# A change to a kernel

A Trainium2 kernel in raw Bass. Each change is traced through the code before it is run; then its result is given, and at the end why.

## The inputs

From the reference program:

~~~python
kernel_name = 'mk_adj_preln_d4_adj_r2_2ba728'
~~~

The reference program's inputs, by name, type and shape:

~~~text
x: float32 [4096, 128]
adj: float32 [4096, 4096]
L0_gnn_W_in: float32 [128, 128]
L0_gnn_W_out: float32 [128, 128]
L1_gnn_W: float32 [128, 128]
L1_gnn_b: float32 [128]
L2_gnn_W: float32 [128, 128]
L2_gnn_b: float32 [128]
L3_gnn_W: float32 [128, 128]
L3_gnn_b: float32 [128]
~~~

## The kernel

This version passes the check below.

~~~python
from contextlib import ExitStack
import concourse.bass as bass
from concourse import mybir
F32 = mybir.dt.float32
F32R = mybir.dt.float32r
ALU = mybir.AluOpType
ACT = mybir.ActivationFunctionType
AX_X = mybir.AxisListType.X
P = 128
EPS = 1e-5
def build_gnn_stack(nc, x, adj, adj_t, w_in, w_out, w1, b1, w2, b2, w3, b3, out):
    NB, D = x.shape[1], x.shape[2]
    assert D == P and NB == 32
    GB = 4
    GW = GB * P
    CB = 2 * GB
    CW = CB * P
    NG = NB // CB
    NQ = NB // GB
    NS = NB
    SWEEPS = 4
    TAIL = 4
    RING = 6
    RING0 = 8
    RAWS = 10
    RAWS1 = 14
    S0 = 2 * NG * NB
    LO_BEHIND = 3
    ctx = ExitStack()
    with ctx:
        def sb(name, shape, dt=F32):
            return ctx.enter_context(nc.sbuf_tensor(name, shape, dt))
        def sem(name):
            return ctx.enter_context(nc.semaphore(name))
        x_sb = sb("x_sb", [P, NB, D])
        h_hi = [sb(f"h_hi{i}", [P, NB, D], F32R) for i in range(2)]
        h_lo = [sb(f"h_lo{i}", [P, NB, D], F32R) for i in range(2)]
        raw = sb("raw", [P, RAWS, CW])
        a_hi = sb("a_hi", [P, RING, CW], F32R)
        a_lo = sb("a_lo", [P, RING, CW], F32R)
        acc = sb("acc", [P, 2, NG - 1, CW])
        prod_t = sb("prod_t", [P, 2, GW])
        w_sb = sb("w_sb", [P, 5, D])
        b_sb = sb("b_sb", [P, 3, D])
        ident = sb("ident", [P, P])
        deg_part = sb("deg_part", [P, 2, NB, NG])
        deg = sb("deg", [P, 4, 2, CB])
        deg_sum = sb("deg_sum", [P, NB])
        inv = sb("inv", [P, 2, CB])
        d_isqrt = sb("d_isqrt", [P, NB])
        zt = sb("zt", [P, GW])
        act_raw = sb("act_raw", [P, GW])
        stats = sb("stats", [P, GB, 6])
        mv = sb("mv", [P, GB, 2])
        std = sb("std", [P, GB])
        rstd = sb("rstd", [P, GB])
        lnscale = sb("lnscale", [P, GB])
        lnbias = sb("lnbias", [P, GB])
        table_warm = sb("table_warm", [P, 1])
        eps_sb = sb("eps_sb", [P, 1])
        minus_half = sb("minus_half", [P, 1])
        newton = sb("newton", [P, 3, GB])
        banks = [ctx.enter_context(nc.psum_tensor(f"bank{i}", [P, GW], F32)) for i in range(8)]
        run_ps = (banks[0:2], banks[2:4], banks[4:6])
        z_ps = banks[6:8]
        quarter_ps = (z_ps[1], banks[0])
        stats0 = zt[:, 0:6 * NB].rearrange("p (b s) -> p b s", s=6)
        mv0 = zt[:, 256:256 + 2 * NB].rearrange("p (b s) -> p b s", s=2)
        std0, rstd0, bias0 = (zt[:, 384 + i * NB:384 + (i + 1) * NB] for i in range(3))
        x_in = [sem(f"x_in{i}") for i in range(NG + 2)]
        const_in = sem("const_in")
        ident_made = sem("ident_made")
        eps_made = sem("eps_made")
        tile_in = [sem(f"tile_in{i}") for i in range(RAWS1)]
        stats0_ready = sem("stats0_ready")
        mv0_ready = sem("mv0_ready")
        std0_ready = sem("std0_ready")
        rstd0_ready = sem("rstd0_ready")
        bias0_ready = sem("bias0_ready")
        sub_hi = sem("sub_hi")
        sub_lo = sem("sub_lo")
        hi_used = sem("hi_used")
        sub_used = sem("sub_used")
        part_copied = sem("part_copied")
        part_added = sem("part_added")
        prod_ready = sem("prod_ready")
        tail_ready = sem("tail_ready")
        z_ready = sem("z_ready")
        z_free = sem("z_free")
        zt_ready = sem("zt_ready")
        silu_ready = sem("silu_ready")
        scaled_ready = sem("scaled_ready")
        x_upd = sem("x_upd")
        stats_ready = sem("stats_ready")
        mv_ready = sem("mv_ready")
        std_ready = sem("std_ready")
        rstd_ready = sem("rstd_ready")
        newton_done = sem("newton_done")
        lnscale_ready = sem("lnscale_ready")
        lnbias_ready = sem("lnbias_ready")
        act_ready = sem("act_ready")
        h_hi_ready = sem("h_hi_ready")
        h_ready = sem("h_ready")
        deg_step = sem("deg_step")
        dsq_ready = sem("dsq_ready")
        plus_ready = sem("plus_ready")
        out_done = sem("out_done")
        runs = []
        seq = []
        step_end = []
        run_end = []
        for i in range(CB):
            for d in range(1, NG):
                seq.append((d - 1, 0, d, i, i == 0, i == CB - 1))
                if i == CB - 1:
                    runs.append((0, d, 0))
                    run_end.append(len(seq) - 1)
        for b in range(NG):
            for kind in range(1 if b == 0 else 0, 2):
                for d in range(b + 1, NG):
                    runs.append((kind, d, b))
                    seq += [(len(runs) - 1, kind, d, b * CB + i, i == 0, i == CB - 1) for i in range(CB)]
                    run_end.append(len(seq) - 1)
            runs += [(0, b, b), (1, b, b)]
            for c in range(b, NG):
                for kind in range(2):
                    seq += [(len(runs) - 2 + kind, kind, b, c * CB + i, c == b and i == 0, c == NG - 1 and i == CB - 1)
                            for i in range(CB)]
            run_end += [len(seq) - 1 - CB, len(seq) - 1]
            step_end.append(len(seq) - 1)
        assert len(seq) == S0
        def run_of(kind, b):
            return runs.index((kind, b, b))
        def run_banks(r):
            return z_ps if r == 3 else run_ps[r % 3 if r < 3 else (r - 1) % 3]
        def run_prior(r):
            return None if r <= 3 else r - 4 if r <= 6 else r - 3
        def drained(r):
            first = sum(b == 0 for _, _, b in runs[:r + 1])
            return 2 * first, 2 * (r + 1 - first)
        order = {1: [(g, k0, k0 + CB) for g in range(3) for k0 in (0, CB)] + [(g, k0, k0 + CB) for k0 in (2 * CB, 3 * CB)
                                                                            for g in range(3)] + [(3, 0, NB)]}
        for sweep in (2, 3, 4):
            order[sweep] = [(0, 0, 3 * CB), (1, 0, 3 * CB), (0, 3 * CB, NB), (1, 3 * CB, NB), (2, 0, NB), (3, 0, NB)]
        pair_of = {(1, 0): 1, (1, 1): 2, (1, 2): 0, (1, 3): 1}
        for sweep in (2, 3, 4):
            for g in range(NG):
                pair_of[sweep, g] = (sweep + g) % 3
        passes = []
        for sweep in range(1, SWEEPS + 1):
            for g, k0, k1 in order[sweep]:
                passes += [(sweep, g, k) for k in range(k0, k1)]
        assert len(passes) == SWEEPS * NG * NS
        n_of = {what: S0 + i for i, what in enumerate(passes)}
        bank_before = {}
        for sweep in range(1, SWEEPS + 1):
            for g in range(NG):
                starts = [what for what in passes if what[2] == 0 and pair_of[what[:2]] == pair_of[sweep, g]
                          and n_of[what] < n_of[sweep, g, 0]]
                bank_before[sweep, g] = starts[-1][:2] if starts else None
        substeps = [(adj if kind else adj_t, d, k) for _, kind, d, k, _, _ in seq]
        substeps += [(adj_t, g, k) for _, g, k in passes]
        raw_place = [n % RAWS if n < S0 else (n - S0) % RAWS1 for n in range(len(substeps))]
        sub_place = [n % RING0 if n < S0 else (n - S0) % RING for n in range(len(substeps))]
        raw_before, sub_before, landed = [], [], []
        raw_last, sub_last, transfers = {}, {}, [0] * RAWS1
        for n in range(len(substeps)):
            raw_before.append(raw_last.get(raw_place[n]))
            raw_last[raw_place[n]] = n
            sub_before.append(sub_last.get(sub_place[n]))
            sub_last[sub_place[n]] = n
            transfers[raw_place[n]] += 16
            landed.append(transfers[raw_place[n]])
        def sub_raw(n):
            i = raw_place[n]
            return raw[:, i, :] if i < RAWS else acc[:, (i - RAWS) % 2, (i - RAWS) // 2, :]
        def partial(kind, d, half):
            return prod_t[:, half, :] if d == 0 else acc[:, kind, d - 1, half * GW:(half + 1) * GW]
        def split(ring, features, n):
            i = sub_place[n]
            if i < RING:
                return ring[:, i, :]
            k = CB * (i - RING + 2)
            return features[:, k:k + CB, :].rearrange("p b f -> p (b f)")
        def sub_hi_of(n):
            return split(a_hi, h_hi[1], n)
        def sub_lo_of(n):
            return split(a_lo, h_lo[1], n)
        PLUS_AHEAD = 5
        plus_cols = {}
        plus_n = {}
        for n, (sweep, g, k) in enumerate(passes, S0):
            if sweep >= 3 and k // CB == g:
                plus_n[n] = len(plus_cols)
                plus_cols[n] = slice(k % CB * P, (k % CB + 1) * P)
        NORMED = 4
        FIRST = [(b, b + GB // 2) for b in range(0, CB, GB // 2)] + [(GB * q, GB * q + GB) for q in range(2, NQ)]
        def split_n(sweep, q):
            return len(FIRST) + sweep * NQ + q
        LN_BEFORE = {0: 0, 2: NQ, 3: 2 * NQ}
        SET_OF = {-1: 0, 0: 1, 1: 0, 2: 1, 3: 0}
        W_OF = {1: 2, 2: 2, 3: 3, 4: 4}
        B_OF = {1: 0, 2: 0, 3: 1, 4: 2}
        def z_row(b, half):
            return 4 * b + half
        def z_col(b, half):
            return 4 * b + 2 + half
        def z_of(sweep, q):
            return 16 + (sweep - 1) * NQ + q
        def prod_of(sweep, q):
            return (sweep - 1) * NQ + q
        slot = {}
        for q in range(NQ):
            slot[1, q] = n_of[1, 0, NB - 1] + 1 + 7 * q if q < NQ - 2 else n_of[2, 0, 0] + 10 * (q - NQ + 2)
            for sweep in (2, 3):
                slot[sweep, q] = n_of[sweep, 0, NB - 1] + 1 + 14 * q
            if q < NQ - 2:
                slot[4, q] = n_of[4, 0, NB - 1] + 1 + 10 * q
        def places(at):
            return {slot[sweep, q] + at[sweep]: (sweep, q) for sweep, q in slot if sweep in at}
        PASS_WEIGHTS = places({1: 1, 2: 1, 3: 1, 4: 1})
        PASS_PROD = places({1: 3, 2: 3, 3: 3, 4: 3})
        PASS_Z = places({1: 5, 2: 5, 3: 6, 4: 5})
        PASS_SILU = places({1: 8, 2: 7})
        PASS_SCALE = places({3: 5})
        PASS_STATS = places({2: 8, 3: 8})
        PASS_STD = places({3: 12})
        PASS_AFFINE = places({2: 11, 3: 13})
        PASS_HI = places({1: 8, 2: 15, 3: 17})
        PASS_LO = places({1: 9, 2: 16, 3: 18})
        DRAIN = {run_end[r] + (4 + r if r < 3 else 7, 7, 4, 4)[runs[r][2]] + half: (r, half)
                 for r in range(len(runs)) for half in range(2)}
        assert len(DRAIN) == 2 * len(runs)
        ROW_WEIGHTS, ROW_ADD = {}, {}
        COL_WEIGHTS, COL_ADD = {}, {}
        DEGREES = {step_end[b] + (9, 9, 6, 8)[b]: b for b in range(NG)}
        for b in range(NG):
            for half in range(2):
                ROW_WEIGHTS[step_end[b] + (2, 2, 2, 9)[b] + 2 * half] = (b, half)
                ROW_ADD[step_end[b] + (11, 11, 7, 14)[b] + (2, 2, 2, 4)[b] * half] = (b, half)
                COL_WEIGHTS[step_end[b] + (16, 16, 12, 20)[b] + 2 * half] = (b, half)
                COL_ADD[step_end[b] + (25, 25, 17, 26)[b] + (2, 2, 4, 6)[b] * half] = (b, half)
        STATS = {step_end[b] + at: 2 * b + half for b, half, at in
                 ((0, 0, 30), (0, 1, 50), (1, 0, 29), (1, 1, 38), (2, 0, 25), (2, 1, 35), (3, 0, 38), (3, 1, 50))}
        STD = {step_end[b] + at: 2 * b + half for b, half, at in
               ((0, 0, 35), (0, 1, 55), (1, 0, 33), (1, 1, 42), (2, 0, 29), (2, 1, 39), (3, 0, 42), (3, 1, 54))}
        AFFINE = {step_end[b] + at: 2 * b + half for b, half, at in
                  ((0, 0, 36), (0, 1, 56), (1, 0, 34), (1, 1, 43), (2, 0, 30), (2, 1, 40), (3, 0, 43), (3, 1, 55))}
        RELU = {step_end[b] + at: 2 * b + half for b, half, at in
                ((0, 0, 40), (0, 1, 60), (1, 0, 37), (1, 1, 46), (2, 0, 33), (2, 1, 43), (3, 0, 46), (3, 1, 58))}
        LO = {step_end[b] + at: 2 * b + half for b, half, at in
              ((0, 0, 41), (0, 1, 61), (1, 0, 38), (1, 1, 47), (2, 0, 34), (2, 1, 44), (3, 0, 47), (3, 1, 59))}
        DSQ = (S0 + 64, S0 + 67, S0 + 70)
        FIRST_STATS = {1: 1, 4: 2, 7: 3, 24: 4, 36: 5, 50: 6, 64: 7, 77: 8, 90: 9}
        FIRST_STD = {2: 1, 6: 2, 9: 3, 28: 4, 40: 5, 54: 6, 68: 7, 81: 8, 94: 9}
        FIRST_RSTD = {2: 1, 5: 2, 8: 3}
        FIRST_AFFINE = {29: 4, 41: 5, 55: 6, 69: 7, 82: 8, 95: 9}
        FIRST_HI = {4: 1, 10: 2, 14: 3}
        FIRST_RELU = {32: 4, 44: 5, 58: 6, 71: 7, 84: 8, 97: 9}
        FIRST_LO = {4: 1, 10: 2, 14: 3, 33: 4, 45: 5, 59: 6, 72: 7, 85: 8, 98: 9}
        def banks_of(sweep, g):
            return run_ps[pair_of[sweep, g]]
        LOAD_X = {16: 3, 36: 4, 62: 5}
        LOAD_W = {72 + 3 * i: i for i in range(5)}
        LOAD_B = {87 + 3 * i: i for i in range(3)}
        def act_blocks(b0, b1):
            return act_raw[:, :].rearrange("p (b f) -> p b f", b=GB)[:, b0 % GB:b0 % GB + b1 - b0, :]
        block = ctx.enter_context(nc.Block())
        @block.sync
        def _(sp):
            def load_x(i):
                b0, b1 = FIRST[i] if i < 2 else (GB, CB) if i == 2 else ((i - 2) * CB, (i - 1) * CB)
                sp.dma_start(x_sb[:, b0:b1, :], x[:, b0:b1, :]).then_inc(x_in[i], 16)
            def load(n):
                source, g, k = substeps[n]
                tile = source[g, k // 2, :, k % 2, :]
                if raw_before[n] is not None:
                    sp.wait_ge(sub_lo, raw_before[n] + 1)
                elif n >= S0:
                    sp.wait_ge(z_ready, (z_col(1, 1), z_col(1, 1), z_row(2, 1), z_col(2, 1))[raw_place[n] - RAWS] + 1)
                sp.dma_start(sub_raw(n), tile).then_inc(tile_in[raw_place[n]], 16)
            load_x(0)
            for n in range(RAWS):
                load(n)
                if n in (1, 4):
                    load_x(1 if n == 1 else 2)
            weights = (w_in, w_out, w1, w2, w3)
            biases = (b1, b2, b3)
            for n in range(RAWS, len(substeps)):
                load(n)
                if n in LOAD_X:
                    load_x(LOAD_X[n])
                if n in LOAD_W:
                    i = LOAD_W[n]
                    sp.dma_start(w_sb[:, i, :], weights[i]).then_inc(const_in, 16)
                if n in LOAD_B:
                    i = LOAD_B[n]
                    sp.dma_start(b_sb[:, i, :], biases[i].rearrange("(a n) -> a n", a=1).to_broadcast([P, D]))\
                      .then_inc(const_in, 16)
            for q in range(NQ - 1):
                sp.wait_ge(x_upd, 2 * NQ + q + 1)
                sp.dma_start(out[:, GB * q:GB * q + GB, :], x_sb[:, GB * q:GB * q + GB, :]).then_inc(out_done, 16)
            for quarter in range(2):
                blocks = slice(GB * NQ - GB + 2 * quarter, GB * NQ - GB + 2 * quarter + 2)
                sp.wait_ge(x_upd, 3 * NQ + quarter)
                sp.dma_start(out[:, blocks, :], x_sb[:, blocks, :]).then_inc(out_done, 16)
            sp.wait_ge(out_done, 16 * (NQ + 1))
        @block.gpsimd
        def _(pool):
            pool.memset(eps_sb[:, :], EPS).then_inc(eps_made, 1)
            pool.memset(ident[:, :], 0.0).then_inc(ident_made, 1)
            pool.memset(minus_half[:, :], -0.5)
            pool.wait_ge(ident_made, 1)
            pool.affine_select(out=ident[:, :], in_=ident[:, :], compare_op=ALU.not_equal, fill=1.0,
                               base=0, pattern=[[-1, P]], channel_multiplier=1).then_inc(ident_made, 1)
            for i in (2, 3):
                pool.wait_ge(rstd0_ready, i + 1)
                pool.wait_ge(h_ready, i - 1)
                for n in range(*FIRST[i]):
                    last = pool.tensor_scalar(act_raw[:, n % GB * D:(n % GB + 1) * D], x_sb[:, n, :], mv0[:, n, 0:1],
                                              rstd0[:, n:n + 1], ALU.subtract, ALU.mult)
                last.then_inc(act_ready, 1)
            for q in range(NQ):
                n = LN_BEFORE[2] + q
                pool.wait_ge(mv_ready, n + 1)
                pool.tensor_tensor(std[:, :], mv[:, :, 1], eps_sb[:, :].to_broadcast([P, GB]), ALU.add)\
                    .then_inc(std_ready, 1)
                pool.wait_ge(std_ready, n + 1)
                pool.tensor_tensor(rstd[:, :], std[:, :], minus_half[:, :].to_broadcast([P, GB]), ALU.pow)\
                    .then_inc(rstd_ready, 1)
        @block.scalar
        def _(act):
            act.wait_ge(eps_made, 1)
            act.activation(table_warm[:, :], eps_sb[:, :], ACT.Sqrt)
            def hi(n, accum=None):
                act.wait_ge(tile_in[raw_place[n]], landed[n])
                if n in plus_cols:
                    act.wait_ge(plus_ready, plus_n[n] + 1)
                if sub_before[n] is not None:
                    act.wait_ge(sub_lo, sub_before[n] + 1)
                    act.wait_ge(hi_used, sub_before[n] + 1)
                if accum is None:
                    act.activation(sub_hi_of(n), sub_raw(n), ACT.Copy).then_inc(sub_hi, 1)
                else:
                    act.activation(sub_hi_of(n), sub_raw(n), ACT.Copy, accum_out=accum).then_inc(sub_hi, 1)
            def first_std(i):
                blocks = slice(*FIRST[i])
                act.wait_ge(mv0_ready, i + 1)
                act.activation(std0[:, blocks], mv0[:, blocks, 1], ACT.Sqrt, bias=eps_sb[:, 0:1]).then_inc(std0_ready, 1)
            def ln_std(sweep, q):
                n = LN_BEFORE[sweep] + q
                act.wait_ge(mv_ready, n + 1)
                act.activation(std[:, :], mv[:, :, 1], ACT.Sqrt, bias=eps_sb[:, 0:1]).then_inc(std_ready, 1)
            def split_hi(sweep, q):
                m = split_n(sweep, q)
                act.wait_ge(act_ready, m + 1)
                act.activation(h_hi[SET_OF[sweep]][:, GB * q:GB * q + GB, :],
                               act_raw[:, :].rearrange("p (b f) -> p b f", b=GB), ACT.Copy).then_inc(h_hi_ready, 1)
            def first_hi(i):
                b0, b1 = FIRST[i]
                act.wait_ge(act_ready, i + 1)
                act.activation(h_hi[0][:, b0:b1, :], act_blocks(b0, b1), ACT.Relu).then_inc(h_hi_ready, 1)
            def first_relu(i):
                b0, b1 = FIRST[i]
                act.wait_ge(bias0_ready, i - NORMED + 1)
                act.wait_ge(h_ready, i)
                for n in range(b0, b1):
                    last = act.activation(act_raw[:, n % GB * D:(n % GB + 1) * D], x_sb[:, n, :], ACT.Relu,
                                          bias=bias0[:, n:n + 1], scale=rstd0[:, n:n + 1])
                last.then_inc(act_ready, 1)
                act.wait_ge(act_ready, i + 1)
                act.activation(h_hi[0][:, b0:b1, :], act_blocks(b0, b1), ACT.Copy).then_inc(h_hi_ready, 1)
            def ln_relu(sweep, q):
                act.wait_ge(lnbias_ready, LN_BEFORE[sweep] + q + 1)
                act.wait_ge(h_ready, split_n(sweep, q))
                for b in range(GB):
                    last = act.activation(act_raw[:, b * D:(b + 1) * D], x_sb[:, GB * q + b, :], ACT.Relu,
                                          bias=lnbias[:, b:b + 1], scale=lnscale[:, b:b + 1])
                last.then_inc(act_ready, 1)
                split_hi(sweep, q)
            def copy_partial(r, half):
                kind, d, _ = runs[r]
                act.wait_ge(sub_used, run_end[r] + 1)
                if d == 0 and kind == 1:
                    act.wait_ge(z_ready, z_row(0, half) + 1)
                act.activation(partial(kind, d, half), run_banks(r)[half][:, :], ACT.Copy).then_inc(part_copied, 1)
            def prod_out(sweep, g, half):
                act.wait_ge(sub_used, n_of[sweep, g, NB - 1] + 1)
                act.wait_ge(z_ready, z_of(sweep, 2 * g + half) - 1)
                act.activation(prod_t[:, half, :], banks_of(sweep, g)[half][:, :], ACT.Copy).then_inc(prod_ready, 1)
            def scale_z(sweep, q):
                act.wait_ge(z_ready, z_of(sweep, q) + 1)
                act.wait_ge(x_upd, (sweep - 2) * NQ + q)
                if q == 0:
                    act.wait_ge(dsq_ready, 3)
                for b in range(GB):
                    last = act.activation(zt[:, b * D:(b + 1) * D], z_ps[q % 2][:, b * D:(b + 1) * D], ACT.Copy,
                                          scale=d_isqrt[:, GB * q + b:GB * q + b + 1])
                last.then_inc(scaled_ready, 1)
            def silu(sweep, q):
                act.wait_ge(zt_ready, z_of(sweep, q) - 16 + 1)
                if sweep == 1:
                    act.wait_ge(h_ready, split_n(1, q))
                    act.activation(act_raw[:, :], zt[:, :], ACT.Silu).then_inc(act_ready, 1)
                else:
                    act.activation(zt[:, :], zt[:, :], ACT.Silu).then_inc(silu_ready, 1)
            def first_layer(n):
                if n in FIRST_STD:
                    first_std(FIRST_STD[n])
                if n in FIRST_HI:
                    first_hi(FIRST_HI[n])
                if n in FIRST_RELU:
                    first_relu(FIRST_RELU[n])
                if n in DRAIN and runs[DRAIN[n][0]][2] == 0:
                    copy_partial(*DRAIN[n])
                if n in STD:
                    ln_std(0, STD[n])
                if n in RELU:
                    ln_relu(0, RELU[n])
                if n == DSQ[1]:
                    act.wait_ge(dsq_ready, 1)
                    act.activation(d_isqrt[:, :], d_isqrt[:, :], ACT.Sqrt).then_inc(dsq_ready, 1)
            first_std(0)
            first_hi(0)
            for n in range(S0):
                _, kind, d, k, _, _ = seq[n]
                hi(n, deg_part[:, 1 - kind, k, d:d + 1])
                first_layer(n)
            for n in range(S0, len(substeps)):
                hi(n)
                first_layer(n)
                if n in PASS_PROD:
                    sweep, q = PASS_PROD[n]
                    prod_out(sweep, q // 2, q % 2)
                if n in PASS_SILU:
                    silu(*PASS_SILU[n])
                if n in PASS_SCALE:
                    scale_z(*PASS_SCALE[n])
                if n in PASS_STD:
                    ln_std(*PASS_STD[n])
                if n in PASS_HI:
                    sweep, q = PASS_HI[n]
                    if sweep == 1:
                        split_hi(sweep, q)
                    else:
                        ln_relu(sweep, q)
            act.wait_ge(tail_ready, 1)
            act.wait_ge(z_ready, z_of(SWEEPS, NQ - 2) - 1)
            act.activation(prod_t[:, 0, :], banks_of(SWEEPS, NG - 1)[0][:, :], ACT.Copy).then_inc(prod_ready, 1)
            act.wait_ge(tail_ready, 2)
            act.wait_ge(z_ready, z_of(SWEEPS, NQ - 1) - 1)
            for quarter in range(2):
                cols = slice(quarter * GW // 2, (quarter + 1) * GW // 2)
                act.activation(prod_t[:, 1, cols], banks_of(SWEEPS, NG - 1)[1][:, cols], ACT.Copy).then_inc(prod_ready, 1)
        @block.vector
        def _(dve):
            def plus(n):
                block = sub_raw(n)[:, plus_cols[n]]
                if plus_n[n] == 0:
                    dve.wait_ge(ident_made, 2)
                dve.wait_ge(tile_in[raw_place[n]], landed[n])
                dve.tensor_tensor(block, block, ident[:, :], ALU.add).then_inc(plus_ready, 1)
            def lo(n):
                if n + PLUS_AHEAD in plus_cols:
                    plus(n + PLUS_AHEAD)
                dve.wait_ge(sub_hi, n + 1)
                if sub_before[n] is not None:
                    dve.wait_ge(sub_used, sub_before[n] + 1)
                dve.tensor_tensor(sub_lo_of(n), sub_raw(n), sub_hi_of(n).bitcast(F32), ALU.subtract).then_inc(sub_lo, 1)
            def first_stats(i):
                blocks = range(*FIRST[i])
                dve.wait_ge(x_in[i if i < 3 else FIRST[i][0] // CB + 2], 16)
                for b in blocks:
                    last = dve.bn_stats(stats0[:, b, :], x_sb[:, b, :])
                last.then_inc(stats0_ready, 1)
                dve.wait_ge(stats0_ready, i + 1)
                for b in blocks:
                    last = dve.bn_aggr(mv0[:, b, :], stats0[:, b, :])
                last.then_inc(mv0_ready, 1)
            def first_rstd(i):
                blocks = slice(*FIRST[i])
                dve.wait_ge(std0_ready, i + 1)
                dve.reciprocal(rstd0[:, blocks], std0[:, blocks]).then_inc(rstd0_ready, 1)
                dve.wait_ge(rstd0_ready, i + 1)
            def first_norm(i):
                for n in range(*FIRST[i]):
                    last = dve.tensor_scalar(act_raw[:, n % GB * D:(n % GB + 1) * D], x_sb[:, n, :], mv0[:, n, 0:1],
                                             rstd0[:, n:n + 1], ALU.subtract, ALU.mult)
                last.then_inc(act_ready, 1)
            def first_affine(i):
                blocks = slice(*FIRST[i])
                first_rstd(i)
                dve.scalar_tensor_tensor(out=bias0[:, blocks], in0=mv0[:, blocks, 0], scalar=-1.0, in1=rstd0[:, blocks],
                                         op0=ALU.mult, op1=ALU.mult).then_inc(bias0_ready, 1)
            def first_lo(i):
                b0, b1 = FIRST[i]
                dve.wait_ge(h_hi_ready, i + 1)
                if i < NORMED:
                    dve.scalar_tensor_tensor(out=h_lo[0][:, b0:b1, :], in0=act_blocks(b0, b1), scalar=0.0,
                                             in1=h_hi[0][:, b0:b1, :].bitcast(F32), op0=ALU.max, op1=ALU.subtract)\
                       .then_inc(h_ready, 1)
                else:
                    dve.tensor_tensor(h_lo[0][:, b0:b1, :], act_blocks(b0, b1), h_hi[0][:, b0:b1, :].bitcast(F32),
                                      ALU.subtract).then_inc(h_ready, 1)
            def split_lo(sweep, q):
                dst = SET_OF[sweep]
                dve.wait_ge(h_hi_ready, split_n(sweep, q) + 1)
                dve.tensor_tensor(h_lo[dst][:, GB * q:GB * q + GB, :],
                                  act_raw[:, :].rearrange("p (b f) -> p b f", b=GB),
                                  h_hi[dst][:, GB * q:GB * q + GB, :].bitcast(F32), ALU.subtract).then_inc(h_ready, 1)
            def ln_stats(sweep, q):
                n = LN_BEFORE[sweep] + q
                for b in range(GB):
                    last = dve.bn_stats(stats[:, b, :], x_sb[:, GB * q + b, :])
                last.then_inc(stats_ready, 1)
                dve.wait_ge(stats_ready, n + 1)
                for b in range(GB):
                    last = dve.bn_aggr(mv[:, b, :], stats[:, b, :])
                last.then_inc(mv_ready, 1)
            def ln_affine(sweep, q):
                n = LN_BEFORE[sweep] + q
                if sweep != 2:
                    dve.wait_ge(std_ready, n + 1)
                    dve.reciprocal(rstd[:, :], std[:, :]).then_inc(rstd_ready, 1)
                    dve.wait_ge(rstd_ready, n + 1)
                    if sweep == 0:
                        dve.tensor_copy(lnscale[:, :], rstd[:, :]).then_inc(lnscale_ready, 1)
                    else:
                        dve.tensor_tensor(lnscale[:, :], rstd[:, :], d_isqrt[:, GB * q:GB * q + GB], ALU.mult)\
                           .then_inc(lnscale_ready, 1)
                else:
                    m = 3 * (n - LN_BEFORE[2])
                    dve.wait_ge(rstd_ready, n + 1)
                    dve.tensor_tensor(newton[:, 0, :], rstd[:, :], rstd[:, :], ALU.mult).then_inc(newton_done, 1)
                    dve.tensor_tensor(newton[:, 1, :], rstd[:, :], d_isqrt[:, GB * q:GB * q + GB], ALU.mult)\
                       .then_inc(newton_done, 1)
                    dve.wait_ge(newton_done, m + 1)
                    dve.scalar_tensor_tensor(out=newton[:, 2, :], in0=newton[:, 0, :], scalar=-0.5, in1=std[:, :],
                                             op0=ALU.mult, op1=ALU.mult).then_inc(newton_done, 1)
                    dve.wait_ge(newton_done, m + 3)
                    dve.scalar_tensor_tensor(out=lnscale[:, :], in0=newton[:, 2, :], scalar=1.5, in1=newton[:, 1, :],
                                             op0=ALU.add, op1=ALU.mult).then_inc(lnscale_ready, 1)
                dve.wait_ge(lnscale_ready, n + 1)
                dve.scalar_tensor_tensor(out=lnbias[:, :], in0=mv[:, :, 0], scalar=-1.0, in1=lnscale[:, :],
                                         op0=ALU.mult, op1=ALU.mult).then_inc(lnbias_ready, 1)
            links = [0]
            def link(ins):
                links[0] += 1
                ins.then_inc(deg_step, 1)
                dve.wait_ge(deg_step, links[0])
            def degrees(b):
                dve.wait_ge(sub_hi, step_end[b] + 1)
                link(dve.tensor_reduce(deg[:, 0, :, :], deg_part[:, :, CB * b:CB * b + CB, :], AX_X, ALU.add))
                link(dve.tensor_scalar(deg[:, 1, :, :], deg[:, 0, :, :], 0.0, None, ALU.max))
                link(dve.tensor_scalar(deg[:, 2, :, :], deg[:, 0, :, :], 0.0, None, ALU.is_le))
                link(dve.tensor_tensor(deg[:, 3, :, :], deg[:, 1, :, :], deg[:, 2, :, :], ALU.add))
                link(dve.reciprocal(inv[:, :, :], deg[:, 3, :, :]))
            def add_partial(r, half):
                kind, d, _ = runs[r]
                part = partial(kind, d, half)
                dve.wait_ge(sub_used, run_end[r] + 1)
                dve.wait_ge(part_copied, drained(len(runs) - 1)[0])
                if drained(r)[1] > 2:
                    dve.wait_ge(part_added, drained(r)[1] - 2 + half)
                dve.tensor_tensor(part, run_banks(r)[half][:, :], part, ALU.add).then_inc(part_added, 1)
            def add_scaled(zi, half, block0, which):
                dve.wait_ge(z_ready, zi + 1)
                if zi > 0:
                    dve.wait_ge(z_free, zi)
                for b in range(GB):
                    last = dve.scalar_tensor_tensor(out=x_sb[:, block0 + b, :], in0=z_ps[half][:, b * D:(b + 1) * D],
                                                    scalar=inv[:, which, half * GB + b:half * GB + b + 1],
                                                    in1=x_sb[:, block0 + b, :], op0=ALU.mult, op1=ALU.add)
                last.then_inc(z_free, 1)
            def z_out(sweep, q):
                zi = z_of(sweep, q)
                half = q % 2
                dve.wait_ge(z_ready, zi + 1)
                z4 = z_ps[half][:, :].rearrange("p (b f) -> p b f", b=GB)
                zt4 = zt[:, :].rearrange("p (b f) -> p b f", b=GB)
                if (sweep - 2) * NQ + q > 0:
                    dve.wait_ge(x_upd, (sweep - 2) * NQ + q)
                if sweep in (1, 2):
                    if q > 0 or sweep == 2:
                        dve.wait_ge(act_ready, split_n(1, q if sweep == 1 else NQ))
                    bias = b_sb[:, B_OF[sweep]:B_OF[sweep] + 1, :].to_broadcast([P, GB, D])
                    ins = dve.tensor_tensor(zt4, z4, bias, ALU.add)
                elif sweep == 3:
                    dve.wait_ge(scaled_ready, q + 1)
                    bias = b_sb[:, B_OF[sweep]:B_OF[sweep] + 1, :].to_broadcast([P, GB, D])
                    ins = dve.tensor_tensor(zt4, zt4, bias, ALU.add)
                else:
                    for b in range(GB):
                        ins = dve.scalar_tensor_tensor(out=zt[:, b * D:(b + 1) * D], in0=z_ps[half][:, b * D:(b + 1) * D],
                                                       scalar=d_isqrt[:, GB * q + b:GB * q + b + 1],
                                                       in1=b_sb[:, B_OF[sweep], :], op0=ALU.mult, op1=ALU.add)
                ins.then_inc(zt_ready, 1)
                if sweep in (3, 4):
                    dve.wait_ge(zt_ready, zi - 16 + 1)
                    dve.scalar_tensor_tensor(out=x_sb[:, GB * q:GB * q + GB, :], in0=zt4, scalar=0.0,
                                             in1=x_sb[:, GB * q:GB * q + GB, :], op0=ALU.max, op1=ALU.add)\
                       .then_inc(x_upd, 1)
            def x_plus_silu(q):
                dve.wait_ge(silu_ready, q + 1)
                dve.tensor_tensor(x_sb[:, GB * q:GB * q + GB, :], zt[:, :].rearrange("p (b f) -> p b f", b=GB),
                                  x_sb[:, GB * q:GB * q + GB, :], ALU.add).then_inc(x_upd, 1)
            def first_layer(n):
                if n in FIRST_LO:
                    first_lo(FIRST_LO[n])
                if n in FIRST_STATS:
                    first_stats(FIRST_STATS[n])
                if n in FIRST_RSTD:
                    i = FIRST_RSTD[n]
                    first_rstd(i)
                    if i == 1:
                        first_norm(i)
                if n in FIRST_AFFINE:
                    first_affine(FIRST_AFFINE[n])
                if n in DRAIN and runs[DRAIN[n][0]][2] > 0:
                    add_partial(*DRAIN[n])
                if n in DEGREES:
                    degrees(DEGREES[n])
                if n in ROW_ADD:
                    b, half = ROW_ADD[n]
                    add_scaled(z_row(b, half), half, CB * b + GB * half, 0)
                if n in COL_ADD:
                    b, half = COL_ADD[n]
                    add_scaled(z_col(b, half), half, CB * b + GB * half, 1)
                if n in STATS:
                    dve.wait_ge(z_free, z_col(STATS[n] // 2, STATS[n] % 2) + 1)
                    ln_stats(0, STATS[n])
                if n in AFFINE:
                    ln_affine(0, AFFINE[n])
                if n in LO:
                    split_lo(0, LO[n])
                if n == DSQ[0]:
                    link(dve.tensor_reduce(deg_sum[:, :], deg_part[:, 0, :, :], AX_X, ALU.add))
                    dve.tensor_scalar(d_isqrt[:, :], deg_sum[:, :], 1.0, None, ALU.add).then_inc(dsq_ready, 1)
                if n == DSQ[2]:
                    dve.wait_ge(dsq_ready, 2)
                    dve.reciprocal(d_isqrt[:, :], d_isqrt[:, :]).then_inc(dsq_ready, 1)
                    dve.wait_ge(dsq_ready, 3)
            first_stats(0)
            first_rstd(0)
            first_norm(0)
            first_lo(0)
            for n in range(S0):
                lo(n)
                first_layer(n)
            for n in range(S0, len(substeps)):
                lo(n)
                first_layer(n)
                if n in PASS_Z:
                    z_out(*PASS_Z[n])
                if n in PASS_STATS:
                    sweep, q = PASS_STATS[n]
                    if sweep == 2:
                        x_plus_silu(q)
                    dve.wait_ge(x_upd, (sweep - 2) * NQ + q + 1)
                    ln_stats(sweep, q)
                if n in PASS_AFFINE:
                    ln_affine(*PASS_AFFINE[n])
                if n in PASS_LO:
                    split_lo(*PASS_LO[n])
            z_out(SWEEPS, NQ - 2)
            for quarter in range(2):
                zi = z_of(SWEEPS, NQ - 1)
                blocks = slice(GB * NQ - GB + 2 * quarter, GB * NQ - GB + 2 * quarter + 2)
                cols = slice(quarter * GW // 2, (quarter + 1) * GW // 2)
                dve.wait_ge(z_ready, zi + 1 + quarter)
                if quarter == 0:
                    dve.wait_ge(x_upd, 3 * NQ - 1)
                for b in (2 * quarter, 2 * quarter + 1):
                    ins = dve.scalar_tensor_tensor(out=zt[:, b * D:(b + 1) * D], in0=quarter_ps[quarter][:, b * D:(b + 1) * D],
                                                   scalar=d_isqrt[:, GB * NQ - GB + b:GB * NQ - GB + b + 1],
                                                   in1=b_sb[:, B_OF[SWEEPS], :], op0=ALU.mult, op1=ALU.add)
                ins.then_inc(zt_ready, 1)
                dve.wait_ge(zt_ready, zi - 16 + 1 + quarter)
                dve.scalar_tensor_tensor(out=x_sb[:, blocks, :], in0=zt[:, cols].rearrange("p (b f) -> p b f", b=2),
                                         scalar=0.0, in1=x_sb[:, blocks, :], op0=ALU.max, op1=ALU.add).then_inc(x_upd, 1)
        @block.tensor
        def _(pe):
            def operands(n):
                if n < S0:
                    r, _, _, k, first, last = seq[n]
                    return h_hi[0][:, k, :], h_lo[0][:, k, :], run_banks(r), first, last
                sweep, g, k = passes[n - S0]
                src = SET_OF[sweep - 1]
                return h_hi[src][:, k, :], h_lo[src][:, k, :], banks_of(sweep, g), k == 0, k == NB - 1
            def hi_products(n):
                hi_w, lo_w, bank, start, _ = operands(n)
                pe.wait_ge(sub_hi, n + 1)
                for weights in (hi_w, lo_w):
                    for half in range(2):
                        last = pe.matmul(bank[half][:, :], weights, sub_hi_of(n)[:, half * GW:(half + 1) * GW],
                                         start=start and weights is hi_w, stop=False)
                last.then_inc(hi_used, 1)
            def lo_products(n):
                hi_w, _, bank, _, stop = operands(n)
                pe.wait_ge(sub_lo, n + 1)
                for half in range(2):
                    last = pe.matmul(bank[half][:, :], hi_w, sub_lo_of(n)[:, half * GW:(half + 1) * GW],
                                     start=False, stop=stop)
                last.then_inc(sub_used, 1)
            def products(n):
                hi_products(n)
                if n > LO_BEHIND:
                    lo_products(n - 1)
                if n < LO_BEHIND:
                    lo_products(n)
            def tail_products(n, hi_w, lo_w, bank, half, stop):
                cols = slice(half * GW, (half + 1) * GW)
                pe.wait_ge(sub_hi, n + 1)
                for weights in (hi_w, lo_w):
                    pe.matmul(bank[half][:, :], weights, sub_hi_of(n)[:, cols], start=False, stop=False)
                pe.wait_ge(sub_lo, n + 1)
                last = pe.matmul(bank[half][:, :], hi_w, sub_lo_of(n)[:, cols], start=False, stop=stop)
                if stop:
                    last.then_inc(tail_ready, 1)
            def weight_product(zi, half, src, w):
                if zi >= 2:
                    pe.wait_ge(z_free if zi < 18 else zt_ready, zi - 1 if zi < 18 else zi - 2 - 16 + 1)
                for b in range(GB):
                    last = pe.matmul(z_ps[half][:, b * D:(b + 1) * D], src[:, b * P:(b + 1) * P], w_sb[:, w, :],
                                     start=True, stop=True)
                last.then_inc(z_ready, 1)
            def first_layer(n):
                if n in ROW_WEIGHTS:
                    b, half = ROW_WEIGHTS[n]
                    if b == 0:
                        if half == 0:
                            pe.wait_ge(const_in, 16 * 8)
                        pe.wait_ge(part_copied, drained(run_of(0, b))[0] - 1 + half)
                    else:
                        pe.wait_ge(part_added, drained(run_of(0, b))[1] - 1 + half)
                    weight_product(z_row(b, half), half, partial(0, b, half), 0)
                if n in COL_WEIGHTS:
                    b, half = COL_WEIGHTS[n]
                    if b == 0:
                        pe.wait_ge(part_copied, drained(run_of(1, b))[0] - 1 + half)
                    else:
                        pe.wait_ge(part_added, drained(run_of(1, b))[1] - 1 + half)
                    weight_product(z_col(b, half), half, partial(1, b, half), 1)
            def finish(sweep, g, half):
                pe.wait_ge(prod_ready, prod_of(sweep, 2 * g + half) + 1)
                weight_product(z_of(sweep, 2 * g + half), half, prod_t[:, half, :], W_OF[sweep])
            def finish_quarter(quarter):
                zi = z_of(SWEEPS, NQ - 1)
                pe.wait_ge(prod_ready, prod_of(SWEEPS, NQ - 1) + 1 + quarter)
                if quarter == 0:
                    pe.wait_ge(zt_ready, zi - 2 - 16 + 1)
                for b in (2 * quarter, 2 * quarter + 1):
                    last = pe.matmul(quarter_ps[quarter][:, b * D:(b + 1) * D], prod_t[:, 1, b * P:(b + 1) * P],
                                     w_sb[:, W_OF[SWEEPS], :], start=True, stop=True)
                last.then_inc(z_ready, 1)
            for n in range(S0):
                r, _, _, k, first, _ = seq[n]
                if first and run_prior(r) is not None:
                    copied, added = drained(run_prior(r))
                    pe.wait_ge(part_copied, copied)
                    if added:
                        pe.wait_ge(part_added, added)
                if n <= step_end[0]:
                    for i, (b0, _) in enumerate(FIRST):
                        if k == b0:
                            pe.wait_ge(h_ready, i + 1)
                products(n)
                first_layer(n)
            for n in range(S0, len(substeps) - TAIL):
                sweep, g, k = passes[n - S0]
                if k == 0:
                    if bank_before[sweep, g] is None:
                        pe.wait_ge(part_added, drained(len(runs) - 3 + g)[1])
                    else:
                        bs, bg = bank_before[sweep, g]
                        pe.wait_ge(prod_ready, prod_of(bs, 2 * bg + 1) + 1)
                if g == 0 and k % GB == 0:
                    pe.wait_ge(h_ready, split_n(sweep - 1, k // GB) + 1)
                products(n)
                first_layer(n)
                if n in PASS_WEIGHTS:
                    sweep, q = PASS_WEIGHTS[n]
                    finish(sweep, q // 2, q % 2)
            lo_products(len(substeps) - TAIL - 1)
            bank = banks_of(SWEEPS, NG - 1)
            hi_set, lo_set = h_hi[SET_OF[SWEEPS - 1]], h_lo[SET_OF[SWEEPS - 1]]
            for half in range(2):
                for s in range(NS - TAIL, NS):
                    tail_products(n_of[SWEEPS, NG - 1, s], hi_set[:, s, :], lo_set[:, s, :], bank, half, s == NS - 1)
                    if half == 1 and s == NS - TAIL // 2 - 1:
                        finish(SWEEPS, NG - 1, 0)
            for quarter in range(2):
                finish_quarter(quarter)
_INS = ['x', 'adj', 'L0_gnn_W_in', 'L0_gnn_W_out', 'L1_gnn_W', 'L1_gnn_b', 'L2_gnn_W', 'L2_gnn_b',
        'L3_gnn_W', 'L3_gnn_b']
_BLOCKS = 32
def _tiled(a):
    n = a.shape[0]
    return a.reshape(n // 256, 2, 128, n // 1024, 1024).transpose(3, 0, 2, 1, 4)
def kernel(**inputs):
    import numpy as _np
    import concourse.bacc as _bacc
    from concourse import mybir as _mybir
    from concourse.bass_utils import run_bass_kernel_spmd as _run
    laid = {}
    for name in _INS:
        a = _np.asarray(inputs[name])
        if name == 'x':
            laid['x'] = a.reshape(_BLOCKS, 128, 128).transpose(1, 0, 2)
        elif name == 'adj':
            laid['adj'] = _tiled(a)
            laid['adj_t'] = _tiled(a.T)
        else:
            laid[name] = a
    nc = _bacc.Bacc("TRN2", target_bir_lowering=False, num_devices=1)
    arrays, args = {}, []
    for name in laid:
        a = _np.ascontiguousarray(laid[name])
        arrays[f"in_{name}_dram"] = a
        args.append(nc.dram_tensor(f"in_{name}_dram", a.shape, _mybir.dt.from_np(a.dtype), kind="ExternalInput").ap())
    args.append(nc.dram_tensor("out_0_dram", (128, _BLOCKS, 128), _mybir.dt.float32, kind="ExternalOutput").ap())
    build_gnn_stack(nc, *args)
    r = _run(nc, [arrays], core_ids=[0])
    got = _np.asarray(r.results[0]["out_0_dram"]).reshape(128, _BLOCKS, 128)
    return _np.ascontiguousarray(got.transpose(1, 0, 2).reshape(_BLOCKS * 128, 128))
~~~

## The check

Each version is built for the chip and then run in the instruction-level simulator with its race detector on. The run must end, and the outputs must be finite and agree with the reference within bounds. A version can fail by a data race, a semaphore race, a deadlock, NaN or inf, wrong values, a read of memory that it has not written, or a refusal by the build. The simulator fills memory that was never written with NaN and refuses most reads of bytes that still belong to an earlier tile.

## Change 1, to the kernel above

~~~diff
--- before.py
+++ after.py
@@ -103,7 +103,7 @@
         h_ready = sem("h_ready")
         deg_step = sem("deg_step")
         dsq_ready = sem("dsq_ready")
-        plus_ready = sem("plus_ready")
+        plus_ready = [sem(f"plus_ready{i}") for i in range(8)]
         out_done = sem("out_done")
         runs = []
         seq = []
@@ -186,7 +186,7 @@
             return split(a_hi, h_hi[1], n)
         def sub_lo_of(n):
             return split(a_lo, h_lo[1], n)
-        PLUS_AHEAD = 5
+        PLUS_AHEAD = 8
         plus_cols = {}
         plus_n = {}
         for n, (sweep, g, k) in enumerate(passes, S0):
@@ -313,6 +313,7 @@
             pool.wait_ge(ident_made, 1)
             pool.affine_select(out=ident[:, :], in_=ident[:, :], compare_op=ALU.not_equal, fill=1.0,
                                base=0, pattern=[[-1, P]], channel_multiplier=1).then_inc(ident_made, 1)
+            pool.wait_ge(ident_made, 2)
             for i in (2, 3):
                 pool.wait_ge(rstd0_ready, i + 1)
                 pool.wait_ge(h_ready, i - 1)
@@ -320,7 +321,11 @@
                     last = pool.tensor_scalar(act_raw[:, n % GB * D:(n % GB + 1) * D], x_sb[:, n, :], mv0[:, n, 0:1],
                                               rstd0[:, n:n + 1], ALU.subtract, ALU.mult)
                 last.then_inc(act_ready, 1)
-            for q in range(NQ):
+            def plus(n):
+                pool.wait_ge(tile_in[raw_place[n]], landed[n])
+                pool.dma_start(sub_raw(n)[:, plus_cols[n]], ident[:, :], accum_op=ALU.add)\
+                    .then_inc(plus_ready[plus_n[n] % 8], 16)
+            def ln_root(q):
                 n = LN_BEFORE[2] + q
                 pool.wait_ge(mv_ready, n + 1)
                 pool.tensor_tensor(std[:, :], mv[:, :, 1], eps_sb[:, :].to_broadcast([P, GB]), ALU.add)\
@@ -328,6 +333,11 @@
                 pool.wait_ge(std_ready, n + 1)
                 pool.tensor_tensor(rstd[:, :], std[:, :], minus_half[:, :].to_broadcast([P, GB]), ALU.pow)\
                     .then_inc(rstd_ready, 1)
+            for n in range(S0, len(substeps)):
+                if n + PLUS_AHEAD in plus_cols:
+                    plus(n + PLUS_AHEAD)
+                if n in PASS_STATS and PASS_STATS[n][0] == 2:
+                    ln_root(PASS_STATS[n][1])
         @block.scalar
         def _(act):
             act.wait_ge(eps_made, 1)
@@ -335,7 +345,7 @@
             def hi(n, accum=None):
                 act.wait_ge(tile_in[raw_place[n]], landed[n])
                 if n in plus_cols:
-                    act.wait_ge(plus_ready, plus_n[n] + 1)
+                    act.wait_ge(plus_ready[plus_n[n] % 8], 16 * (plus_n[n] // 8 + 1))
                 if sub_before[n] is not None:
                     act.wait_ge(sub_lo, sub_before[n] + 1)
                     act.wait_ge(hi_used, sub_before[n] + 1)
@@ -454,15 +464,7 @@
                 act.activation(prod_t[:, 1, cols], banks_of(SWEEPS, NG - 1)[1][:, cols], ACT.Copy).then_inc(prod_ready, 1)
         @block.vector
         def _(dve):
-            def plus(n):
-                block = sub_raw(n)[:, plus_cols[n]]
-                if plus_n[n] == 0:
-                    dve.wait_ge(ident_made, 2)
-                dve.wait_ge(tile_in[raw_place[n]], landed[n])
-                dve.tensor_tensor(block, block, ident[:, :], ALU.add).then_inc(plus_ready, 1)
             def lo(n):
-                if n + PLUS_AHEAD in plus_cols:
-                    plus(n + PLUS_AHEAD)
                 dve.wait_ge(sub_hi, n + 1)
                 if sub_before[n] is not None:
                     dve.wait_ge(sub_used, sub_before[n] + 1)
~~~

### Trace

**Step 1. Hunks in order.**
- `plus_ready` becomes eight semaphores.
- `PLUS_AHEAD` goes from 5 to 8.
- Pool gains `pool.wait_ge(ident_made, 2)` after `affine_select`.
- Pool's `for q in range(NQ)` becomes `ln_root(q)`. A Pool `plus(n)` is added: an accumulating DMA of `ident` into a 128-column piece of `sub_raw(n)`, adding 16 to `plus_ready[plus_n[n] % 8]`.
- Pool gains a loop over n from S0 that issues `plus(n + 8)` and calls `ln_root` at the sweep-2 entries of `PASS_STATS`.
- ScalarE's `hi` waits for `16 * (plus_n[n] // 8 + 1)` on the chosen semaphore.
- VectorE loses `plus`, including its `ident_made` and `tile_in` waits.

**Step 2. Is the DMA legal?** The destination is `raw` or `acc` in SBUF and the source is `ident` in SBUF. Both are F32 and [128, 128], with partitions in dim 0. The Trainium skill's DMA page ties per-element accumulate to the GpSimd queue, which is where it is issued. No cast is involved. Each destination element is named once. The operands are acceptable.

**Step 3. Is `ident` complete?** The memset takes `ident_made` to 1 and `affine_select` takes it to 2. The new wait for 2 comes before any `plus`, and nothing writes `ident` later. VectorE's removed wait guarded only its own read of `ident`, which is gone as well.

**Step 4. Are the tile bytes ordered?** Pool waits `tile_in[raw_place[n]] >= landed[n]`, so the load has landed. ScalarE's `hi(n)` is meant to wait for the addition. VectorE's `lo(n)` waits `sub_hi >= n + 1`, which follows `hi(n)`. The slot's next load waits `sub_lo >= raw_before + 1`, hence after `lo(n)`. So the next `tile_in` increment for that slot is also ordered behind Pool's wait. This chain holds provided that the wait on `plus_ready` truly stands for the nth addition.

**Step 5. Can Pool's new order deadlock?** S0 = 2·4·32 = 256, and each sweep has 128 passes, so sweep 2 starts at 384 and sweep 3 at 512. `n_of[2, 0, 31]` = 384 + 55 = 439, so `slot[2, q]` = 440 + 14q and the stats trips are 448, 462, …, 546.

Take the trip 546. Pool first issues `plus(554)` if that is a diagonal tile. Its load would need `lo(540)`, which VectorE has done before its stats at 546. `ln_root(7)` then waits for `mv_ready >= 16`, which VectorE gives at 546. The affine that uses the root comes at 549.

For the earliest additions, n = 512 to 519, Pool issues at trips 504 to 511. The trip 504 also holds `ln_root(4)`, after `plus(512)`. The load of 512 needs `lo(498)`, which precedes the stats at 504. `hi(513)` onward can wait on Pool past `ln_root(4)`, but VectorE's stats at 504 depend on nothing from 513. No cycle closes here. All eight roots stay in the order q = 0..7, so `std_ready` and `rstd_ready` keep their counts.

**Step 6. Which additions share a semaphore?** In sweep 3 the order is (0, 0..23), (1, 0..23), (0, 24..31), (1, 24..31), (2, 0..31), (3, 0..31). The diagonal tiles and their indices are:
- g = 0, k 0..7: n = 512..519, indices 0..7.
- g = 1, k 8..15: n = 544..551, indices 8..15.
- g = 2, k 16..23: n = 592..599, indices 16..23.
- g = 3, k 24..31: n = 632..639, indices 24..31.
- sweep 4, g = 0, k 0..7: n = 640..647, indices 32..39.
- sweep 4, g = 1: n = 672..679, indices 40..47, then 720..727 and 760..767.

Indices i and i + 8 share a semaphore. Their distances in n are 32, 48, 40, then 8 for the pair 24 and 32, then 32, 48 and 40 again.

**Step 7. Do the wide distances order the reuse?** The raw ring has `RAWS1 = 14` places, so the load of n waits for `lo(n - 14)`. For indices 0 and 8, the load of 544 waits for `lo(530)`, which follows `hi(512)` and its wait for 16. Pool's `plus(544)` waits for that load. The second increment thus follows the first wait. A distance above 14 always closes this way.

**Step 8. Does the distance of 8 order it?** Index 24 is n = 632, place (632 − 256) % 14 = 12, semaphore 0, wait value 16·(3 + 1) = 64. Index 32 is n = 640, place 384 % 14 = 6, the same semaphore, wait value 80. The load of 640 follows `raw_before` = 626, so it needs only `sub_lo >= 627`. That proves `hi(626)` ran, not `hi(632)`.

Does Pool's loop counter supply the order? `plus(640)` is issued at trip 632, but Pool waits for nothing of substep 632. Its only wait there is `tile_in[6] >= landed[640]`. The last `ln_root` was at trip 546. Pool therefore may issue 632 through 640 one behind another, and nothing makes it wait for the DMA at 632 to finish.

Does sharing the Pool queue help? The skill's DMA page says that DMAs on one queue are not ordered in completion, since the 16 engines finish independently. It also warns that two DMAs in flight on one semaphore can let a wait pass early, because the later one's engine increments fill the count.

With semaphore 0 at 48, some of the 16 increments that bring it to 64 may come from the addition for 640 while part of the addition for 632 is outstanding. ScalarE's wait for 64 in `hi(632)` can thus be met by different increments. The same holds for the seven other pairs, 633/641 to 639/647.

**Step 9. Consequence and remaining places.** If that wait passes early, `hi(632)` reads `acc` bytes that the DMA is still changing, a data race that follows from the semaphore one. Neither the eight semaphores nor the lookahead of 8 bounds the DMAs in flight; the 14-place ring does. Elsewhere `act_ready`, `std` and `rstd` use is unchanged.

**Step 10. Weighing.** Operands, identity, tile reuse and deadlock come out clean. The one fault is the reuse of `plus_ready[0..7]` across the boundary of sweeps 3 and 4, where tiles eight apart share a counter and fourteen may be loaded. The likely forecast is a semaphore race there. Same-queue increments may be taken as ordered, so a pass stays possible.

Verdict before the run: it fails with a semaphore race (chance of passing: 33 in 100).

### Result

The version failed with a semaphore race.

~~~text
SemaphoreRace: Pool (I-1726) increments semaphore 154:plus_ready0 from 64 to 80 and is not ordered after Activation (I-4778)'s wait for it >= 64, which can be met by Pool (I-1710) (incremented it to 64) and also by this update: on hardware the wait may pass after either.
~~~

## Trying a fix

Step 8 found this fault: `plus_ready0` goes from 64 to 80 with index 32, `plus(640)`, while Activation's wait for 64 in `hi(632)` may be open. A repair must order the reuse behind that wait; `sub_hi >= 633` does, and keeps eight semaphores.

~~~diff
--- before.py
+++ after.py
@@ -323,4 +323,6 @@
                 last.then_inc(act_ready, 1)
             def plus(n):
+                if plus_n[n] >= 8:
+                    pool.wait_ge(sub_hi, list(plus_cols)[plus_n[n] - 8] + 1)
                 pool.wait_ge(tile_in[raw_place[n]], landed[n])
                 pool.dma_start(sub_raw(n)[:, plus_cols[n]], ident[:, :], accum_op=ALU.add)\
~~~

`hi` waits on `plus_ready` before the activation that increments `sub_hi`, so each reuse now follows the wait of the index eight earlier; all eight pairs 632/640 to 639/647 are covered. The risk is a deadlock, but `hi(632)` needs `plus(632)`, issued at trip 624, and nothing from `plus(640)`. The last `ln_root` is at trip 546, and the earlier waits name substeps at least 32 behind. A fault hidden behind the first remains possible but unlikely. Chance of passing: 91 in 100.

The patched version passed the check.

The pass confirms that `pool.wait_ge(sub_hi, …)` closes the semaphore race and no deadlock follows; the patched version was not run on a chip. It cures the fault and keeps the eight semaphores and the additions on Pool. It gives up issuing the additions for 640 to 647 before `hi` of the tile eight earlier. For the wider-spaced indices the load already gave that order, so there the wait adds none. The try says that a repair must order the reuse behind ScalarE's wait; that is stricter than the rule, since ordering it behind the completion of the earlier addition would also do.

## Why change 1 failed

An update that could also meet a wait must be ordered after that wait, or after the increments that the wait counted. The increment from 64 to 80 is ordered after neither. Before the change a single `plus_ready` was raised one at a time by in-order VectorE adds, so each later increment was ordered after the counted ones.

A chip can be harmed: the Trainium skill's DMA page says two DMAs in flight on one semaphore can let a wait pass before the first has landed. That is not run here.

The trace in hindsight. The forecast before the first run was right. Step 8 decided it, and its pair, wait value and slot order hold when recounted, as do the distances of step 6. The result settles the doubt whether same-queue DMA increments count as ordered: here they did not. The data race of step 9 is a consequence that the patched version does not have. Its pass, with one more wait on Pool, supports step 5, that no cycle closes in Pool's new order.

To carry over. When in-order engine adds become DMAs counted on a rotating set of semaphores, list every pair sharing a semaphore, including across the boundary of two sweeps, and check that a wait orders the later DMA after the consumer's wait for the earlier one, or after the earlier DMA's completion. A lookahead equal to the number of semaphores does not give that order when the tile ring is deeper.
